# A change to a kernel

A Trainium2 kernel in raw Bass. Each change is traced through the code before it is run; then its result is given, and at the end why.

## The inputs

From the reference program:

~~~python
kernel_name = 'mk_flamingo_gated_d1_seqx_r4_84fd6c'
~~~

The reference program's inputs, by name, type and shape:

~~~text
x: float32 [4, 1024, 256]
ctx_768: float32 [4, 77, 192]
g_xattn: float32 [1]
g_ffn: float32 [1]
L0_xattn_ln1_g: float32 [256]
L0_xattn_ln1_b: float32 [256]
L0_xattn_ln2_g: float32 [192]
L0_xattn_ln2_b: float32 [192]
L0_xattn_Wq: float32 [256, 256]
L0_xattn_bq: float32 [256]
L0_xattn_Wk: float32 [192, 256]
L0_xattn_bk: float32 [256]
L0_xattn_Wv: float32 [192, 256]
L0_xattn_bv: float32 [256]
L0_xattn_Wo: float32 [256, 256]
L0_xattn_bo: float32 [256]
L0_ffn_gate_w: float32 [256, 8]
L0_ffn_gate_b: float32 [8]
L0_ffn_w1: float32 [8, 256, 1024]
L0_ffn_b1: float32 [8, 1024]
L0_ffn_w2: float32 [8, 1024, 256]
L0_ffn_b2: float32 [8, 256]
~~~

## The kernel

This version passes the check below. Parts that the changes do not touch are left out, as marked.

~~~python
import concourse.bass as bass
from concourse import mybir
from contextlib import ExitStack
def gated_attention_and_routed_experts(
    nc, x, ctx_768, g_xattn, g_ffn, ln1_g, ln1_b, ln2_g, ln2_b, Wq, bq, Wk, bk, Wv, bv, Wo, bo,
    gate_w, gate_b, w1, b1, w2, b2, out,
):
    F32, F16, I32, U32 = mybir.dt.float32, mybir.dt.float16, mybir.dt.int32, mybir.dt.uint32
    ALU = mybir.AluOpType
    ACT = mybir.ActivationFunctionType
    AX = mybir.AxisListType
    ds = bass.ds
    P = 128
    B, L, D = x.shape
    _, LC, DC = ctx_768.shape
    E, _, H = w1.shape
    KO = 2
    T = L // P
    NT = B * T
    ND = D // P
    NH = H // P
# ... lines 22 to 26 left out
    PS = HT * P
    S = (KO * B * L + E * (PS - 1)) // PS
    SP = HT * S + 2
# ... lines 30 to 35 stand in the diff
    U = 4
    LOOPS = (S - 3) // U
    HC = 512 // PS
    NHB = NH // HC
    assert ND == 2 and NBLK == 2 and B * L == 4096 and LC <= P and NC <= 512
    xrows = nc.dram_tensor("xrows", (B * L + P, XW), F32, kind="Internal").ap()
    sums = nc.dram_tensor("sums", (B * L + P, D), F32, kind="Internal").ap()
    with ExitStack() as ctx:
        def sb(name, shape, dt=F32):
            return ctx.enter_context(nc.sbuf_tensor(name, shape, dt))
        def sem(name):
            return ctx.enter_context(nc.semaphore(name))
        bank = [ctx.enter_context(nc.psum_tensor(f"bank{i}", [P, 512], F32)) for i in range(8)]
        w1h = sb("w1h", [P, E * ND * H], F16)
        w1l = sb("w1l", [P, E * ND * H], F16)
        w2h = sb("w2h", [P, E * NH * D], F16)
        w2l = sb("w2l", [P, E * NH * D], F16)
        RAW = ND * H + NH * D
        pool0 = sb("pool0", [P, 2 * RAW])
        raw = [pool0[:, i * RAW:(i + 1) * RAW] for i in range(2)]
# ... lines 56 to 75 left out
        ones = sb("ones", [P, P])
        ones16 = sb("ones16", [P, P], F16)
        zero16 = sb("zero16", [P, P], F16)
        before16 = sb("before16", [P, P], F16)
        iotaR = sb("iotaR", [P, P], F16)
        iotaJ = sb("iotaJ", [P, E * JE], F16)
        iota_e = sb("iota_e", [P, E])
# ... lines 83 to 93 left out
        tg = sb("tg", [P, 2])
# ... lines 95 to 99 left out
        gbr = sb("gbr", [P, E])
# ... lines 101 to 129 left out
        xb = [sb(f"xb{i}", [P, T, D]) for i in range(1)]
        xext = sb("xext", [P, T, XW])
        xhat = [xext[:, i, 0:D] for i in range(T)]
# ... lines 133 to 139 left out
        mv = sb("mv", [P, T, 2])
        vv = sb("vv", [P, T])
        rs = sb("rs", [P, T])
# ... lines 143 to 146 left out
        lg = sb("lg", [P, T, E])
        lgd = sb("lgd", [P, T, E])
        ex = sb("ex", [P, T, E])
        mx = sb("mx", [P, T, 8])
        ix = sb("ix", [P, T, 8], U32)
        ixf = sb("ixf", [P, KO, T])
        oh = sb("oh", [P, KO, T, E])
        msk = sb("msk", [P, T, E])
        msk16 = sb("msk16", [P, T, E], F16)
        gs = sb("gs", [P, T])
        gr = sb("gr", [P, T])
        ge = sb("ge", [P, T, E])
        macc = sb("macc", [P, E], F16)
        msum = sb("msum", [P, E])
        ohp = sb("ohp", [P, KO * T, E])
        lp = sb("lp", [P, KO * T])
        lpi = sb("lpi", [P, KO * T], I32)
        ri = sb("ri", [P, KO * T], I32)
        ji = sb("ji", [P, KO * T], I32)
        rf = sb("rf", [P, KO * T])
        jf = sb("jf", [P, KO * T])
# ... lines 168 to 174 stand in the diff
        bnd = sb("bnd", [P, 2])
        bnd2 = sb("bnd2", [P, 2], I32)
        sclr = sb("sclr", [P, 2])
        scl = sb("scl", [P, 2])
        gg = sb("gg", [P, 1])
        b1raw = sb("b1raw", [P, E * NH])
# ... lines 181 to 204 left out
        s_const = sem("s_const")
        s_zrow = sem("s_zrow")
        s_zst = sem("s_zst")
# ... lines 208 to 215 left out
        s_b1k = sem("s_b1k")
# ... lines 217 to 246 left out
        s_rs = sem("s_rs")
        s_nm = sem("s_nm")
        s_xhat = sem("s_xhat")
# ... lines 250 to 262 left out
        s_xn = sem("s_xn")
        s_t2 = sem("s_t2")
        s_xnT = sem("s_xnT")
        s_lg = sem("s_lg")
        s_lgb = sem("s_lgb")
        s_mx8 = sem("s_mx8")
        s_ix = sem("s_ix")
        s_ixf = sem("s_ixf")
        s_lgd = sem("s_lgd")
        s_ex = sem("s_ex")
        s_oh = sem("s_oh")
        s_msk = sem("s_msk")
        s_m16 = sem("s_m16")
        s_gs = sem("s_gs")
        s_gr = sem("s_gr")
        s_gtg = sem("s_gtg")
# ... lines 279 to 285 stand in the diff
        s_lpi = sem("s_lpi")
        s_ri = sem("s_ri")
        s_ji = sem("s_ji")
        s_rf = sem("s_rf")
        s_cf = sem("s_cf")
# ... lines 291 to 296 stand in the diff
        s_nrm = sem("s_nrm")
        s_nrmc = sem("s_nrmc")
        s_bnd = sem("s_bnd")
# ... lines 300 to 341 left out
        g_turn = sem("g_turn")
# ... lines 343 to 346 left out
        s_raw = [sem(f"s_raw{k}") for k in range(EB)]
        g_xg = [sem(f"g_xg{u}") for u in range(U)]
        def tile_tokens(ap, b):
            return ap[ds(b * L, L), :].rearrange("(p i) d -> p i d", p=P)
# ... lines 351 to 354 left out
        def some(count):
            return not (isinstance(count, int) and count <= 0)
# ... lines 357 to 360 left out
        def _(sp):
            def row(ap, n):
                return ap.rearrange("(a n) -> a n", a=1).to_broadcast([P, n])
            sp.dma_start(ctx_s[0:LC, :, :], ctx_768.rearrange("b l d -> l b d")).then_inc(s_ctx, 16)
            sp.dma_start(ln2r[:, 0, :], row(ln2_g, DC)).then_inc(s_ctx, 16)
            sp.dma_start(ln2r[:, 1, :], row(ln2_b, DC)).then_inc(s_ctx, 16)
            for j, g in enumerate((g_xattn, g_ffn)):
                sp.dma_start(gates_in[:, j:j + 1], row(g, 1)).then_inc(s_small, 16)
            sp.dma_start(bor, row(bo, D)).then_inc(s_small, 16)
            sp.dma_start(gbr[:], row(gate_b, E)).then_inc(s_small, 16)
            with nc.allow_non_contiguous_dma(reason="columns of small vectors"):
                for dst, src in ((ln1c[:, 0:ND], ln1_g), (ln1c[:, ND:2 * ND], ln1_b), (bqc[:], bq),
                                 (bkc[:], bk), (bvc[:], bv)):
                    sp.dma_start(dst, src.rearrange("(c p) -> p c", p=P)).then_inc(s_small, 16)
            for dst, src in ((Wk_s, Wk), (Wv_s, Wv)):
                sp.dma_start(dst[:, 0, :], src[0:P, :]).then_inc(s_w, 16)
                sp.dma_start(dst[0:DC2, 1, :], src[P:DC, :]).then_inc(s_w, 16)
            for dst, src in ((Wq_s, Wq), (Wo_s, Wo), (gw_s, gate_w)):
                sp.dma_start(dst[:], src.rearrange("(c p) n -> p c n", p=P)).then_inc(s_w, 16)
            sp.dma_start(b1row, b1.rearrange("e (c p) -> (e c) p", p=P)).then_inc(s_b1, 16)
            sp.dma_start(xb[0][:], tile_tokens(x_rows, 0)).then_inc(s_x, 16)
            def load_x(b):
                sp.dma_start(xb[0][:], tile_tokens(x_rows, b)).then_inc(s_x, 16)
            def load_expert(b, k):
                sp.dma_start(raw[k][:, 0:ND * H].rearrange("p (c h) -> p c h", c=ND),
                             w1_v[:, ds((b * EB + k) * ND, ND), :]).then_inc(s_raw[k], 16)
                sp.dma_start(raw[k][:, ND * H:].rearrange("p (c h) -> p c h", c=NH),
                             w2_v[:, ds((b * EB + k) * NH, NH), :]).then_inc(s_raw[k], 16)
                sp.dma_start(b2s[:, ds((b * EB + k) * D, D)],
                             b2[ds(b * EB + k, 1), :].to_broadcast([P, D])).then_inc(s_raw[k], 16)
            def store_x1(b):
# ... lines 392 to 399 stand in the diff
            load_expert(0, 0)
            load_expert(0, 1)
            def next_batch(b):
                store_x1(b)
# ... lines 404 to 412 stand in the diff
            with sp.Fori(1, B - 1) as b:
# ... lines 414 to 426 stand in the diff
            g.memset(xext[:, 0, :], 0.0).then_inc(s_zrow, 1)
            g.memset(ident[:], 0.0).then_inc(s_const, 1)
            g.memset(ones[:], 1.0).then_inc(s_const, 1)
            g.memset(incl[:], 1.0).then_inc(s_const, 1)
            g.memset(own_e[:], 1.0).then_inc(s_const, 1)
            g.memset(ones16[:], 1.0).then_inc(s_const, 1)
            g.memset(zero16[:], 0.0).then_inc(s_const, 1)
# ... lines 434 to 439 stand in the diff
                   allow_small_or_imprecise_dtypes=True).then_inc(s_const, 1)
            g.iota(iota_e[:], [[1, E]], base=0, channel_multiplier=0,
                   allow_small_or_imprecise_dtypes=True).then_inc(s_const, 1)
            g.iota(iota_s[:], [[1, SP]], base=0, channel_multiplier=0,
                   allow_small_or_imprecise_dtypes=True).then_inc(s_const, 1)
            hb_ = B // 2
            g.iota(tokv[:, 0:hb_ * T], [[L, hb_], [1, T]], base=-B * L // 2, channel_multiplier=T,
                   allow_small_or_imprecise_dtypes=True).then_inc(s_const, 1)
# ... lines 448 to 454 stand in the diff
                            pattern=[[1, P]], channel_multiplier=-1).then_inc(s_cst2, 1)
            g.affine_select(out=incl[:], in_=incl[:], compare_op=ALU.is_ge, fill=0.0, base=0,
                            pattern=[[1, E], [-1, E]], channel_multiplier=0).then_inc(s_cst2, 1)
# ... lines 458 to 461 left out
                            pattern=[[-P, NBLK], [JE, E]], channel_multiplier=-1).then_inc(s_cst3, 1)
            pool.wait_ge(s_mv2, 2)
            g.tensor_tensor(rs2[0:LC, :], rs2[0:LC, :], neghalf[0:LC, 0:B], ALU.pow).then_inc(s_rs2, 1)
# ... lines 465 to 474 stand in the diff
                    g.tensor_tensor(rs[:, lo:hi], vv[:, lo:hi], neghalf[:, lo:hi], ALU.pow).then_inc(s_rs3, 1)
                root(b, 1)
# ... lines 477 to 484 stand in the diff
                for h in range(HT):
                    g.tensor_copy(idx[u * HT + h][:], idx_tab[:, ds(s * HT + h, 1)]).then_inc(g_ix, 1)
                pool.wait_ge(g_ix, (s + 1) * HT)
                pool.sem_inc(g_turn)
                for h in range(HT):
                    g.indirect_dma_start(out=xg[u][:, h, :], out_offset=None, in_=xrows,
                                         in_offset=bass.IndirectOffsetOnAxis(ap=idx[u * HT + h][:, 0:1], axis=0)
                                         ).then_inc(g_xg[u], 16)
            def scatter(s, u):
                at = [idx_out[u % 2 * HT + h] for h in range(HT)]
                for h in range(HT):
                    g.tensor_copy(at[h][:], idx_tab[:, ds(s * HT + h, 1)]).then_inc(g_ix2, 1)
                pool.wait_ge(g_ix2, (s + 1) * HT)
                pool.wait_ge(g_y2, s + 1)
                for h in range(HT):
                    if some(s * HT + h):
                        pool.wait_ge(g_out, (s * HT + h) * 16)
                    pool.sem_inc(g_turn)
                    g.indirect_dma_start(out=sums, out_offset=bass.IndirectOffsetOnAxis(ap=at[h][:, 0:1], axis=0),
                                         in_=y2[u % 2][:, h, :], in_offset=None, compute_op=ALU.add).then_inc(g_out, 16)
            for s in range(U):
                gather(s, s)
            def step(s, u, i=None, last=False):
# ... lines 508 to 523 left out
        def _(act):
            a = nc.scalar
            act.wait_ge(s_small, 16 * 9)
            a.activation(tg[:], gates_in[:], ACT.Tanh).then_inc(s_tanh, 1)
# ... lines 528 to 537 left out
            a.copy(b1raw[:], bank[7][:, 0:E * NH]).then_inc(s_b1c, 1)
# ... lines 539 to 544 left out
            for c in range(ND):
                act.wait_ge(s_kq, c + 1)
# ... lines 547 to 569 stand in the diff
                    act.wait_ge(s_p2, b * T)
# ... lines 571 to 578 stand in the diff
                        act.wait_ge(s_sc, b * T + i - 1)
                    else:
                        if some(b * T):
                            act.wait_ge(s_lg, b * T)
# ... lines 583 to 604 stand in the diff
                if some(NHB * (s - 1)):
                    act.wait_ge(g_mm1, NHB * (s - 1))
                a.copy(xh[u % 2], bank[6 + u % 2][:, 0:ND * PS]).then_inc(g_xh, 1)
            def h_hi(s, u):
                for j in range(NHB):
                    act.wait_ge(g_hb, NHB * s + j + 1)
                    if some(s - 1):
                        act.wait_ge(g_mm2, s - 1)
                    a.activation(hh[u % 2][:, j * 512:(j + 1) * 512], hb[j], ACT.Relu).then_inc(g_hh, 1)
            def y_scale(s, u):
                act.wait_ge(g_y1, s + 1)
                act.wait_ge(g_q, s + 1)
                if some((s - 1) * HT * 16):
                    act.wait_ge(g_out, (s - 1) * HT * 16)
                for h in range(HT):
# ... lines 620 to 627 stand in the diff
                if not (isinstance(s, int) and s + 1 >= S):
                    h_hi(s + 1, u + 1)
# ... lines 630 to 640 left out
        def _(dve):
            v = nc.vector
            def first_norms(b):
                dve.wait_ge(s_x, (b + 1) * 16)
                for lo, hi in PARTS:
                    for i in range(lo, hi):
                        v.bn_stats(st[:, i, :], xb[0][:, i, :]).then_inc(s_st, 1)
                    dve.wait_ge(s_st, b * T + hi)
                    v.memset(tick[:], 0)
                    for i in range(lo, hi):
                        v.bn_aggr(mv[:, i, :], st[:, i, :]).then_inc(s_mv, 1)
                    dve.wait_ge(s_mv, b * T + hi)
                    v.tensor_scalar(vv[:, lo:hi], mv[:, lo:hi, 1], 1.0 + EPS, EPS * EPS, ALU.mult, ALU.add).then_inc(s_vv, 1)
# ... lines 654 to 656 left out
            dve.wait_ge(s_st2, B)
            for b in range(B):
# ... lines 659 to 665 stand in the diff
                v.tensor_scalar(ctx_s[0:LC, b, :], ctx_s[0:LC, b, :], mv2[0:LC, b, 0:1], rs2[0:LC, b:b + 1],
                                ALU.subtract, ALU.mult).then_inc(s_x2, 1)
            dve.wait_ge(s_x2, B)
            v.tensor_tensor(ctx_s[0:LC, :, :], ctx_s[0:LC, :, :],
                            ln2r[0:LC, 0:1, :].to_broadcast([LC, B, DC]), ALU.mult).then_inc(s_x2g, 1)
            dve.wait_ge(s_x2g, 1)
            v.tensor_tensor(ctx_s[0:LC, :, :], ctx_s[0:LC, :, :],
                            ln2r[0:LC, 1:2, :].to_broadcast([LC, B, DC]), ALU.add).then_inc(s_x2b, 1)
            v.tensor_copy(pnum[:], jpos_i[:]).then_inc(s_pn, 1)
            dve.wait_ge(s_pn, 1)
            v.tensor_scalar(empty[:], pnum[:], float(B * L // 2 + 1), None, ALU.add).then_inc(s_pn, 1)
# ... lines 677 to 681 left out
            v.tensor_tensor(uq[:], bank[7][:, 0:ND], bqc[:], ALU.add).then_inc(s_uc, 1)
            dve.wait_ge(s_b1c, 1)
            v.tensor_copy(b1s[:], b1raw[:]).then_inc(s_b1k, 1)
            first_norms(0)
            dve.wait_ge(s_tanh, 1)
            for b in range(B):
                dve.wait_ge(s_vo, b + 1)
                v.tensor_tensor(VO[0:LC, b * D:(b + 1) * D], bank[b % 2][0:LC, 0:D], bor[0:LC, :], ALU.add).then_inc(s_voc, 1)
            dve.wait_ge(s_voc, B)
            v.tensor_scalar(VO[0:LC, :], VO[0:LC, :], tg[0:LC, 0:1], None, ALU.mult).then_inc(s_vob, 1)
            def norms_of_expert(b, k):
                e = b * EB + k
                dve.wait_ge(s_nrm, e + 1)
# ... lines 695 to 697 left out
            def scales(b, k):
                e = b * EB + k
                dve.wait_ge(s_pow, e + 1)
                v.scalar_tensor_tensor(bnd[:, 0:1], nrm[:, 0:1], float(D) ** 0.5, nrm[:, 2:3], ALU.mult,
                                       ALU.add).then_inc(s_bnd, 1)
# ... lines 703 to 708 left out
                v.reciprocal(sclr[:], bnd2[:].bitcast(F32)).then_inc(s_sclr, 1)
# ... lines 710 to 712 left out
                v.tensor_scalar(scl[:, 0:1], sclr[:, 0:1], 2.0 ** 14, None, ALU.mult)
                v.tensor_scalar(scl[:, 1:2], sclr[:, 1:2], 2.0 ** 13, None, ALU.mult).then_inc(s_scl, 1)
            def lo_scales(b, k):
                e = b * EB + k
                dve.wait_ge(s_scl, e + 1)
                v.tensor_tensor(gg[:], scl[:, 0:1], scl[:, 1:2], ALU.mult).then_inc(s_gg, 1)
                v.tensor_scalar(b1s[:, ds(e * NH, NH)], b1s[:, ds(e * NH, NH)], scl[:, 0:1], None, ALU.mult).then_inc(s_b1e, 1)
                dve.wait_ge(s_gg, e + 1)
                v.reciprocal(inv[:, ds(e, 1)], gg[:]).then_inc(s_inve, 1)
                v.tensor_scalar(b2s[:, ds(e * D, D)], b2s[:, ds(e * D, D)], gg[:], None, ALU.mult).then_inc(s_b2e, 1)
            def lo_piece(b, k, n, pieces=T):
                e = b * EB + k
                j, m = divmod(n, pieces // 2)
                wh, wl, size = ((w1h, w1l, ND * H), (w2h, w2l, NH * D))[j]
                w = size // (pieces // 2)
                if m == 0:
                    dve.wait_ge(s_hi1, 2 * e + j + 1)
                ins = v.scalar_tensor_tensor(wl[:, ds(e * size + m * w, w)],
                                             raw[k][:, j * ND * H + m * w:j * ND * H + (m + 1) * w], scl[:, j:j + 1],
                                             wh[:, ds(e * size + m * w, w)], ALU.mult, ALU.subtract)
                if n == pieces - 1:
                    ins.then_inc(s_lo, 1)
            def lo_parts(b, k):
# ... lines 736 to 741 stand in the diff
                    v.tensor_tensor(ohp[:, k * T:(k + 1) * T, :], oh[:, k, :, :],
                                    bank[4][:, 128:128 + T * E].rearrange("p (t e) -> p t e", t=T), ALU.mult).then_inc(s_ohp, 1)
                dve.wait_ge(s_ohp, 2 * (b + 1))
                v.tensor_reduce(lp[:], ohp[:], AX.X, ALU.add).then_inc(s_lp, 1)
                v.tensor_reduce(msum[:], msk[:].rearrange("p t e -> p e t"), AX.X, ALU.add).then_inc(s_msum, 1)
# ... lines 747 to 749 left out
                v.tensor_tensor(macc[:], macc[:], msum[:], ALU.add).then_inc(s_macc, 1)
# ... lines 751 to 754 left out
                v.tensor_copy(rf[:], ri[:]).then_inc(s_rf, 1)
# ... lines 756 to 758 left out
                v.scalar_tensor_tensor(cf[:], ixf[:].rearrange("p k t -> p (k t)"), float(JE), jf[:], ALU.mult,
                                       ALU.add).then_inc(s_cf, 1)
                dve.wait_ge(s_cf, b + 1)
# ... lines 762 to 770 stand in the diff
            def residual(b, i):
                dve.wait_ge(s_o, b * T + i + 1)
                v.scalar_tensor_tensor(xb[0][:, i, :], bank[2 + i % 2][:, 0:D], rsum[:, i:i + 1], xb[0][:, i, :],
                                       ALU.mult, ALU.add).then_inc(s_x1, 1)
            def stats3(b, i):
                dve.wait_ge(s_x1, b * T + i + 1)
                v.bn_stats(st[:, i, :], xb[0][:, i, :]).then_inc(s_st3, 1)
                if i == PARTS[0][1] - 1:
                    variance3(b, 0)
            def variance3(b, f):
                lo, hi = PARTS[f]
                dve.wait_ge(s_st3, b * T + hi)
                v.memset(tick[:], 0)
                for i in range(lo, hi):
                    v.bn_aggr(mv[:, i, :], st[:, i, :]).then_inc(s_mv3, 1)
                dve.wait_ge(s_mv3, b * T + hi)
# ... lines 787 to 813 stand in the diff
                dve.wait_ge(s_pr, (b + 1) * T)
                v.reciprocal(rsum[:], psum_p[:]).then_inc(s_rsum, 1)
# ... lines 816 to 831 left out
                for i in range(T):
                    for f, (lo, hi) in enumerate(PARTS):
                        if i == lo:
                            dve.wait_ge(s_rs3, NPT * b + f + 1)
                    v.tensor_scalar(xext[:, i, 0:D], xb[0][:, i, :], mv[:, i, 0:1], rs[:, i:i + 1], ALU.subtract,
                                    ALU.mult).then_inc(s_xn, 1)
# ... lines 838 to 880 stand in the diff
            dve.wait_ge(s_cnt, 1)
            v.tensor_scalar(ntf[:], bank[5][:, 0:E], float(PS - 1), None, ALU.add).then_inc(s_r1, 1)
# ... lines 883 to 890 left out
            v.tensor_tensor(cum, incl[:], ntf[:].rearrange("p (a e) -> p a e", a=1).to_broadcast([P, E, E]),
                            ALU.mult).then_inc(s_r2, 1)
            dve.wait_ge(s_r2, 1)
            v.tensor_reduce(endf[:], cum, AX.X, ALU.add).then_inc(s_r3, 1)
            dve.wait_ge(s_r3, 1)
            v.tensor_tensor(begf[:], endf[:], ntf[:], ALU.subtract).then_inc(s_r4, 1)
            dve.wait_ge(s_r4, 1)
            dve.wait_ge(s_cst3, 1)
            for j, src in enumerate((begf, ntf)):
                v.tensor_tensor(pick[:, j, :, :], own_e[:], src[:].rearrange("p (a e) -> p a e", a=1).to_broadcast(
                    [P, NBLK, E]), ALU.mult).then_inc(s_r5, 1)
            dve.wait_ge(s_r5, 2)
            v.tensor_reduce(picked[:], pick, AX.X, ALU.add).then_inc(s_r6, 1)
            dve.wait_ge(s_r6, 1)
            v.tensor_scalar(tgt[:], picked[:, 0, :], jpos[:, 0:1], None, ALU.add).then_inc(s_r7, 1)
            v.tensor_scalar(bad[:], picked[:, 1, :], jpos[:, 0:1], 1000.0, ALU.is_le, ALU.mult).then_inc(s_r7, 1)
            dve.wait_ge(s_r7, 2)
            v.tensor_tensor(tgv[:], tgt[:], bad[:], ALU.add).then_inc(s_r8, 1)
# ... lines 909 to 937 left out
            def x_lo(s, u, i=None):
                e = dve.value_load(eid[0:1, ds(s * HT, 1)], min_val=0, max_val=E - 1)
                if some(s - 3):
                    dve.wait_ge(g_y2, s - 3)
                dve.wait_ge(g_xg[u % U], (turn_of(s, u, i) + 1) * HT * 16)
                v.tensor_tensor(q[u % U][:], xg[u % U][:, :, ds(e + D, 1)].rearrange("p h a -> p (h a)"),
                                inv[:, ds(e, 1)].to_broadcast([P, HT]), ALU.mult).then_inc(g_q, 1)
                dve.wait_ge(g_xh, s + 1)
                v.tensor_tensor(xl[u % 2], bank[6 + u % 2][:, 0:ND * PS], xh[u % 2], ALU.subtract).then_inc(g_xl, 1)
            def h_parts(s, u, first=False):
                e = dve.value_load(eid[0:1, ds(s * HT, 1)], min_val=0, max_val=E - 1)
                pb = u % 2
                for j in range(NHB):
# ... lines 951 to 953 left out
                    v.tensor_tensor(hb[j].rearrange("p (c t) -> p c t", c=HC),
                                    bank[j][:, :].rearrange("p (c t) -> p c t", c=HC),
                                    b1s[:, ds(e * NH + HC * j, HC)].rearrange("p (c a) -> p c a", a=1).to_broadcast([P, HC, PS]),
                                    ALU.add).then_inc(g_hb, 1)
                for j in range(NHB):
                    dve.wait_ge(g_hh, NHB * s + j + 1)
                    v.scalar_tensor_tensor(hl[pb][:, j * 512:(j + 1) * 512], hb[j], 0.0, hh[pb][:, j * 512:(j + 1) * 512],
                                           ALU.max, ALU.subtract).then_inc(g_hl, 1)
            def y_sum(s, u, i=None):
                e = dve.value_load(eid[0:1, ds(s * HT, 1)], min_val=0, max_val=E - 1)
                if some(s - 1):
                    dve.wait_ge(g_y2, s - 1)
                dve.wait_ge(g_mm2, s + 1)
                v.tensor_tensor(y1[u % 2], bank[4 + u % 2][:, :].rearrange("p (h d) -> p h d", h=HT),
# ... lines 968 to 975 stand in the diff
                if not (isinstance(s, int) and s + 1 >= S):
                    h_parts(s + 1, u + 1)
# ... lines 978 to 986 left out
        def _(pe):
# ... lines 988 to 1006 left out
            t.transpose(bank[7][:, 0:E * NH], b1row, ident[0:E * NH, 0:E * NH]).then_inc(s_b1T, 1)
# ... lines 1008 to 1037 left out
            pe.wait_ge(s_kqc, ND)
            def norms(b, k):
                e = b * EB + k
# ... lines 1041 to 1053 stand in the diff
                    pe.wait_ge(ready, b * T + i + 1)
                    if some(b * T + i - 1 if i >= 2 else b * T):
                        pe.wait_ge(free, b * T + i - 1 if i >= 2 else b * T)
                    for c in range(ND):
                        mm = t.transpose(bank[i % 2][:, c * P:(c + 1) * P], src[:, c * P:(c + 1) * P], ident[:])
                    mm.then_inc(done, 1)
                def scores(i):
# ... lines 1061 to 1063 left out
                    else:
                        if some(b * T):
                            pe.wait_ge(s_x1, b * T)
                    o = bank[2 + i % 2][:, 0:LC]
                    for c in range(ND):
                        t.matmul(o, xT[i % 2][:, c, :], KQ[c][:, ds(b * LC, LC)], start=c == 0, stop=False)
                    t.matmul(o, ones[0:1, :], cst[0:1, ds(b * LC, LC)], start=False, stop=True).then_inc(s_sc, 1)
                if some(b * T):
                    pe.wait_ge(s_xnT, b * T)
# ... lines 1073 to 1080 stand in the diff
                norms(b, 0)
                def attend(i):
                    pe.wait_ge(s_prT, b * T + i + 1)
# ... lines 1084 to 1087 left out
                    t.matmul(bank[2 + i % 2][:, 0:D], prT[i % 2][0:LC, :], VO[0:LC, ds(b * D, D)], start=True,
# ... lines 1089 to 1099 left out
                def logits(i):
                    pe.wait_ge(s_xnT, b * T + i + 1)
                    if i == 0:
                        if some(2 * b):
# ... lines 1104 to 1107 left out
                    mm.then_inc(s_lg, 1)
                pe.wait_ge(s_prT, (b + 1) * T)
                for i in range(T):
                    turn(xext[:, i, :], i, s_xn, s_t2, s_xnT)
# ... lines 1112 to 1130 stand in the diff
                mm = t.matmul(bank[6 + k][:, 0:P], zero16[:], zero16[:], start=False, stop=True)
            mm.then_inc(s_ltt, 1)
            pe.wait_ge(s_macc, B)
            t.matmul(bank[5][:, 0:E], ones16[:], macc[:], start=True, stop=True).then_inc(s_cnt, 1)
# ... lines 1135 to 1141 left out
            def turn_rows(s, u, i=None):
                pe.wait_ge(g_xg[u % U], (turn_of(s, u, i) + 1) * HT * 16)
                if some(s - 1):
                    pe.wait_ge(g_xl, s - 1)
                for c in range(ND):
                    for h in range(HT):
                        mm = t.transpose(bank[6 + u % 2][:, c * PS + h * P:c * PS + (h + 1) * P],
                                         xg[u % U][:, h, c * P:(c + 1) * P], ident[:])
                mm.then_inc(g_T, 1)
            def expert_of(s):
                return pe.value_load(eid[0:1, ds(s * HT, 1)], min_val=0, max_val=E - 1)
            def hidden(s, u, e):
                pb = u % 2
                pe.wait_ge(g_xl, s + 1)
                for j in range(NHB):
                    if some(NHB * (s - 1) + j + 1):
                        pe.wait_ge(g_hb, NHB * (s - 1) + j + 1)
                    for c2 in range(HC):
                        c = HC * j + c2
                        o = bank[j][:, c2 * PS:(c2 + 1) * PS]
                        for dc in range(ND):
                            at = ds(e * (ND * H) + (dc * H + c * P), P)
# ... lines 1164 to 1166 left out
                            mm = t.matmul(o, w1l[:, at], xh[pb][:, xs], start=False, stop=dc == ND - 1)
                    mm.then_inc(g_mm1, 1)
            def output(s, u, e):
                pb = u % 2
                if some(s - 1):
                    pe.wait_ge(g_y1, s - 1)
                pe.wait_ge(g_hl, NHB * (s + 1))
                for h in range(HT):
                    o = bank[4 + pb][:, h * D:(h + 1) * D]
                    for c in range(NH):
                        at = ds(e * (NH * D) + c * D, D)
                        hs = slice(c * PS + h * P, c * PS + (h + 1) * P)
                        t.matmul(o, hh[pb][:, hs], w2h[:, at], start=c == 0, stop=False)
                        t.matmul(o, hh[pb][:, hs], w2l[:, at], start=False, stop=False)
# ... lines 1181 to 1188 stand in the diff
                after = None
                if not (isinstance(s, int) and s + 1 >= S):
                    after = expert_of(s + 1)
# ... lines 1192 to 1226 left out
~~~

## The check

Each version is built for the chip and then run in the instruction-level simulator with its race detector on. The run must end, and the outputs must be finite and agree with the reference within bounds. A version can fail by a data race, a semaphore race, a deadlock, NaN or inf, wrong values, a read of memory that it has not written, or a refusal by the build. The simulator fills memory that was never written with NaN and refuses most reads of bytes that still belong to an earlier tile.

## Change 1, to the kernel above

~~~diff
--- before.py
+++ after.py
@@ -30,6 +30,8 @@
     XW = D + E
     PARTS = ((0, T // 2), (T // 2, T))
     NPT = len(PARTS)
+    LAG = 3
+    HOTS = [range(3 * i, KO * T if i == T - LAG - 1 else 3 * i + 3) for i in range(T - LAG)]
     EPS = 1e-5
     SCALE = float(Wq.shape[1]) ** -0.5
     EB = E // B
@@ -168,7 +170,7 @@
         cf = sb("cf", [P, KO * T])
         Roh = [sb(f"Roh{i}", [P, P], F16) for i in range(2)]
         Joh = [sb(f"Joh{i}", [P, E * JE], F16) for i in range(2)]
-        ssq = sb("ssq", [P, 4])
+        ssq = sb("ssq", [P, 6])
         tick = sb("tick", [P, 1])
         bsq = sb("bsq", [P, NH])
         nrm = sb("nrm", [P, 3])
@@ -279,7 +281,8 @@
         s_ge = sem("s_ge")
         s_gx = sem("s_gx")
         s_outd = sem("s_outd")
-        s_xrd = sem("s_xrd")
+        s_xrx = sem("s_xrx")
+        s_xrg = sem("s_xrg")
         s_pos = sem("s_pos")
         s_ohp = sem("s_ohp")
         s_lp = sem("s_lp")
@@ -291,6 +294,7 @@
         s_msum = sem("s_msum")
         s_macc = sem("s_macc")
         s_R = sem("s_R")
+        s_J = sem("s_J")
         s_inv = sem("s_inv")
         s_ltt = sem("s_ltt")
         s_ssq = sem("s_ssq")
@@ -392,8 +396,11 @@
                 sp.wait_ge(s_x1, (b + 1) * T)
                 sp.dma_start(tile_tokens(sums, b), xb[0][:]).then_inc(s_outd, 16)
             def store_rows(b):
+                sp.wait_ge(s_xn, (b + 1) * T)
+                sp.dma_start(tile_tokens(xrows, b)[:, :, 0:D], xext[:, :, 0:D]).then_inc(s_xrx, 16)
+            def store_gates(b):
                 sp.wait_ge(s_gx, b + 1)
-                sp.dma_start(tile_tokens(xrows, b), xext[:]).then_inc(s_xrd, 16)
+                sp.dma_start(tile_tokens(xrows, b)[:, :, D:XW], xext[:, :, D:XW]).then_inc(s_xrg, 16)
             sp.wait_ge(s_zrow, 1)
             sp.dma_start(xrows[B * L:B * L + P, :], xext[:, 0, :]).then_inc(s_zst, 16)
             sp.dma_start(sums[B * L:B * L + P, :], xext[:, 0, 0:D]).then_inc(s_zst, 16)
@@ -404,9 +411,10 @@
                 sp.wait_ge(s_outd, (b + 1) * 16)
                 sp.wait_ge(s_xn, (b + 1) * T)
                 load_x(b + 1)
+                store_rows(b)
                 sp.wait_ge(s_lo, 2 * b + 1)
                 load_expert(b + 1, 0)
-                store_rows(b)
+                store_gates(b)
                 sp.wait_ge(s_lo, 2 * b + 2)
                 load_expert(b + 1, 1)
             next_batch(0)
@@ -414,13 +422,15 @@
                 next_batch(b)
             store_x1(B - 1)
             store_rows(B - 1)
+            store_gates(B - 1)
             sp.wait_ge(g_out, S * HT * 16)
             for b in range(B):
                 sp.dma_start(out_rows[b * L:(b + 1) * L, :].rearrange("(p r) d -> p (r d)", p=P),
                              sums[b * L:(b + 1) * L, :].rearrange("(p r) d -> p (r d)", p=P)).then_inc(s_final, 16)
             sp.wait_ge(s_final, B * 16)
             sp.wait_ge(s_outd, B * 16)
-            sp.wait_ge(s_xrd, B * 16)
+            sp.wait_ge(s_xrx, B * 16)
+            sp.wait_ge(s_xrg, B * 16)
         @block.gpsimd
         def _(pool):
             g = nc.gpsimd
@@ -434,6 +444,7 @@
             g.memset(neghalf[:], -0.5).then_inc(s_const, 1)
             g.memset(half[:], 0.5).then_inc(s_const, 1)
             g.memset(macc[:], 0.0).then_inc(s_const, 1)
+            g.memset(ssq[:], 0.0).then_inc(s_const, 1)
             g.iota(iotaR[:], [[1, P]], base=0, channel_multiplier=0,
                    allow_small_or_imprecise_dtypes=True).then_inc(s_const, 1)
             g.iota(iotaJ[:], [[1, E * JE]], base=0, channel_multiplier=0,
@@ -448,7 +459,7 @@
             g.iota(tokv[:, hb_ * T:], [[L, hb_], [1, T]], base=1, channel_multiplier=T,
                    allow_small_or_imprecise_dtypes=True).then_inc(s_const, 1)
             g.iota(jpos_i[:], [[0, 1]], base=0, channel_multiplier=1).then_inc(s_const, 1)
-            pool.wait_ge(s_const, 16)
+            pool.wait_ge(s_const, 17)
             g.affine_select(out=ident[:], in_=ident[:], compare_op=ALU.not_equal, fill=1.0, base=0,
                             pattern=[[-1, P]], channel_multiplier=1).then_inc(s_cst2, 1)
             g.affine_select(out=before16[:], in_=ones16[:], compare_op=ALU.is_ge, fill=0.0, base=-1,
@@ -465,10 +476,30 @@
             def root(b, k):
                 pool.wait_ge(s_nrmc, b * EB + k + 1)
                 g.tensor_tensor(nrm[:], nrm[:], half[:, 0:1].to_broadcast([P, 3]), ALU.pow).then_inc(s_pow, 1)
+            def place_hots(b):
+                pool.wait_ge(s_cf, b + 1)
+                for n in range(KO * T):
+                    if n >= 2:
+                        pool.wait_ge(s_inv, b * KO * T + n - 1)
+                    if n != 1:
+                        pool.sem_inc(g_turn)
+                    g.tensor_scalar(Roh[n % 2][:], iotaR[:], rf[:, n:n + 1], None, ALU.is_equal).then_inc(s_R, 1)
             def norms(b):
                 for f, (lo, hi) in enumerate(PARTS):
                     pool.wait_ge(s_vv, NPT * b + f + 1)
                     g.tensor_tensor(rs[:, lo:hi], vv[:, lo:hi], neghalf[:, lo:hi], ALU.pow).then_inc(s_rs, 1)
+                    if f == 0:
+                        pool.wait_ge(s_zst, 32)
+                        if some(b * 16):
+                            pool.wait_ge(s_xrx, b * 16)
+                            pool.wait_ge(s_t2, b * T)
+                    pool.wait_ge(s_rs, NPT * b + f + 1)
+                    pool.sem_inc(g_turn)
+                    for i in range(lo, hi):
+                        g.tensor_scalar(xhat[i], xb[0][:, i, :], mv[:, i, 0:1], rs[:, i:i + 1], ALU.subtract,
+                                        ALU.mult).then_inc(s_xhat, 1)
+                if not isinstance(b, int):
+                    place_hots(b - 1)
                 root(b, 0)
                 for f, (lo, hi) in enumerate(PARTS):
                     pool.wait_ge(s_vv3, NPT * b + f + 1)
@@ -477,8 +508,10 @@
             norms(0)
             with pool.Fori(1, B) as b:
                 norms(b)
+            place_hots(B - 1)
             pool.wait_ge(s_idx, 1)
-            pool.wait_ge(s_xrd, B * 16)
+            pool.wait_ge(s_xrx, B * 16)
+            pool.wait_ge(s_xrg, B * 16)
             pool.wait_ge(s_outd, B * 16)
             pool.wait_ge(s_zst, 32)
             def gather(s, u):
@@ -547,23 +580,30 @@
                 a.activation(KQ[c][:], bank[4 + c][:, 0:NC], ACT.Copy, scale=ln1s[:, c:c + 1]).then_inc(s_kqc, 1)
             act.wait_ge(s_cp, 1)
             a.mul(cst[:], bank[6][0:1, 0:NC], SCALE).then_inc(s_cc, 1)
-            def squares(b, k):
-                act.wait_ge(s_raw[k], (b + 1) * 48)
-                if some(b * EB + k):
-                    act.wait_ge(s_nrm, b * EB + k)
-                if k == 0:
-                    act.wait_ge(s_b1k, 1)
-                for j, junk in enumerate((w1l, w2l)):
-                    src = raw[k][:, j * ND * H:(j + 1) * ND * H]
-                    a.activation(junk[:, ds((b * EB + k) * ND * H, ND * H)], src, ACT.Square, accum_out=ssq[:, j:j + 1])
-                a.activation(bsq[:], b1raw[:, ds((b * EB + k) * NH, NH)], ACT.Square,
-                             accum_out=ssq[:, 2:3]).then_inc(s_ssq, 1)
+            def squares(b, k, part):
+                e = b * EB + k
+                if part == 0:
+                    act.wait_ge(s_raw[k], (b + 1) * 48)
+                    if some(e):
+                        act.wait_ge(s_nrm, e)
+                    if k == 0:
+                        act.wait_ge(s_b1k, 1)
+                j, m = part % 2, part // 2
+                n = ND * H // 2
+                a.activation((w1l, w2l)[j][:, ds(e * 2 * n + m * n, n)],
+                                   raw[k][:, (2 * j + m) * n:(2 * j + m + 1) * n], ACT.Square,
+                                   accum_out=ssq[:, 3 * m + j:3 * m + j + 1])
+                if part == 3:
+                    a.activation(bsq[:], b1raw[:, ds(e * NH, NH)], ACT.Square, accum_out=ssq[:, 2:3]).then_inc(s_ssq, 1)
             def hi_parts(b, k):
                 act.wait_ge(s_scl, b * EB + k + 1)
                 a.activation(w1h[:, ds((b * EB + k) * ND * H, ND * H)], raw[k][:, 0:ND * H], ACT.Copy,
                              scale=scl[:, 0:1]).then_inc(s_hi1, 1)
                 a.activation(w2h[:, ds((b * EB + k) * NH * D, NH * D)], raw[k][:, ND * H:], ACT.Copy,
                              scale=scl[:, 1:2]).then_inc(s_hi1, 1)
+            def gate_exp(b):
+                act.wait_ge(s_lgd, b + 1)
+                a.activation(ex[:], lgd[:], ACT.Exp).then_inc(s_ex, 1)
             def softmax_exp(b, i):
                 act.wait_ge(s_nm, b * T + i + 1)
                 if some(b * T):
@@ -571,8 +611,7 @@
                 a.activation(pr[i], bank[2 + i % 2][:, 0:LC], ACT.Exp, bias=nms[:, i:i + 1],
                              accum_out=psum_p[:, i:i + 1]).then_inc(s_pr, 1)
             def batch(b):
-                if not isinstance(b, int):
-                    squares(b, 0)
+                last = None if isinstance(b, int) else b - 1
                 for i in range(T):
                     act.wait_ge(s_t1, b * T + i + 1)
                     if i >= 2:
@@ -583,22 +622,28 @@
                     a.copy(xT[i % 2][:], bank[i % 2][:, 0:ND * P].rearrange("p (c t) -> p c t", c=ND)).then_inc(s_xT, 1)
                     if i >= 2:
                         softmax_exp(b, i - 2)
+                    if last is not None:
+                        if i == 1:
+                            gate_exp(last)
+                        if i in (2, 3, 4, 5):
+                            squares(b, 0, i - 2)
                 softmax_exp(b, T - 2)
                 softmax_exp(b, T - 1)
                 hi_parts(b, 0)
-                squares(b, 1)
+                for part in range(4):
+                    squares(b, 1, part)
                 for i in range(T):
                     act.wait_ge(s_t2, b * T + i + 1)
                     if i >= 2:
                         act.wait_ge(s_lg, b * T + i - 1)
                     a.copy(xT[i % 2][:], bank[i % 2][:, 0:ND * P].rearrange("p (c t) -> p c t", c=ND)).then_inc(s_xnT, 1)
-                act.wait_ge(s_lgd, b + 1)
-                a.activation(ex[:], lgd[:], ACT.Exp).then_inc(s_ex, 1)
                 hi_parts(b, 1)
-            squares(0, 0)
+            for part in range(4):
+                squares(0, 0, part)
             batch(0)
             with act.Fori(1, B) as b:
                 batch(b)
+            gate_exp(B - 1)
             act.wait_ge(s_lo, 2 * B)
             def x_hi(s, u):
                 act.wait_ge(g_T, s + 1)
@@ -620,8 +665,8 @@
                     ins = a.activation(y2[u % 2][:, h, :], y1[u % 2][:, h, :], ACT.Copy, scale=q[u % U][:, h:h + 1])
                 ins.then_inc(g_y2, 1)
             x_hi(0, 0)
+            x_hi(1, 1)
             h_hi(0, 0)
-            x_hi(1, 1)
             def step(s, u, i=None):
                 if not (isinstance(s, int) and s + 2 >= S):
                     x_hi(s + 2, u)
@@ -659,7 +704,7 @@
                 ins = v.bn_aggr(mv2[0:LC, b, :], st2[0:LC, b, :])
             ins.then_inc(s_mv2, 1)
             dve.wait_ge(s_mv2, 1)
-            dve.wait_ge(s_const, 16)
+            dve.wait_ge(s_const, 17)
             v.tensor_scalar(rs2[0:LC, :], mv2[0:LC, :, 1], EPS, None, ALU.add).then_inc(s_mv2, 1)
             dve.wait_ge(s_rs2, 1)
             for b in range(B):
@@ -736,6 +781,44 @@
                 lo_scales(b, k)
                 for n in range(2):
                     lo_piece(b, k, n, 2)
+            def choices(b):
+                dve.wait_ge(s_lg, (b + 1) * T)
+                v.tensor_tensor(lg[:], bank[4][:, 0:T * E].rearrange("p (t e) -> p t e", t=T),
+                                gbr[:].rearrange("p (a e) -> p a e", a=1).to_broadcast([P, T, E]), ALU.add).then_inc(s_lgb, 1)
+                dve.wait_ge(s_lgb, b + 1)
+                v.memset(tick[:], 0)
+                for i in range(T):
+                    v.max(mx[:, i, :], lg[:, i, :]).then_inc(s_mx8, 1)
+                dve.wait_ge(s_mx8, (b + 1) * T)
+                v.memset(tick[:], 0)
+                for i in range(T):
+                    v.max_index(ix[:, i, :], mx[:, i, :], lg[:, i, :]).then_inc(s_ix, 1)
+                v.tensor_tensor(lgd[:], lg[:], mx[:, :, 0:1].to_broadcast([P, T, E]), ALU.subtract).then_inc(s_lgd, 1)
+                dve.wait_ge(s_ix, (b + 1) * T)
+                v.tensor_copy(ixf[:].rearrange("p k t -> p t k"), ix[:, :, 0:KO]).then_inc(s_ixf, 1)
+                dve.wait_ge(s_ixf, b + 1)
+                for k in range(KO):
+                    v.tensor_tensor(oh[:, k, :, :], iota_e[:].rearrange("p (a e) -> p a e", a=1).to_broadcast([P, T, E]),
+                                    ixf[:, k, :].rearrange("p (t a) -> p t a", a=1).to_broadcast([P, T, E]),
+                                    ALU.is_equal).then_inc(s_oh, 1)
+                dve.wait_ge(s_oh, 2 * (b + 1))
+                v.tensor_tensor(msk[:], oh[:, 0, :, :], oh[:, 1, :, :], ALU.add).then_inc(s_msk, 1)
+                dve.wait_ge(s_msk, b + 1)
+                v.tensor_copy(msk16[:], msk[:]).then_inc(s_m16, 1)
+            def gates(b):
+                dve.wait_ge(s_ex, b + 1)
+                v.tensor_reduce(gs[:], ex[:], AX.X, ALU.add).then_inc(s_gs, 1)
+                v.tensor_tensor(ge[:], ex[:], msk[:], ALU.mult).then_inc(s_ge, 1)
+                dve.wait_ge(s_gs, b + 1)
+                v.reciprocal(gr[:], gs[:]).then_inc(s_gr, 1)
+                dve.wait_ge(s_gr, b + 1)
+                v.tensor_scalar(gr[:], gr[:], tg[:, 1:2], None, ALU.mult).then_inc(s_gtg, 1)
+                dve.wait_ge(s_gtg, b + 1)
+                dve.wait_ge(s_ge, b + 1)
+                if some(b * 16):
+                    dve.wait_ge(s_xrg, b * 16)
+                v.tensor_tensor(xext[:, :, D:XW], ge[:], gr[:].rearrange("p (t a) -> p t a", a=1).to_broadcast([P, T, E]),
+                                ALU.mult).then_inc(s_gx, 1)
             def places(b):
                 dve.wait_ge(s_pos, b + 1)
                 for k in range(KO):
@@ -762,9 +845,8 @@
             def one_hots(b, n):
                 if n >= 2:
                     dve.wait_ge(s_inv, b * KO * T + n - 1)
-                v.tensor_scalar(Roh[n % 2][:], iotaR[:], rf[:, n:n + 1], None, ALU.is_equal)
                 v.tensor_scalar(Joh[n % 2][:], iotaJ[:], cf[:, n:n + 1], tokv[:, ds(b * T + n % T, 1)],
-                                ALU.is_equal, ALU.mult).then_inc(s_R, 1)
+                                ALU.is_equal, ALU.mult).then_inc(s_J, 1)
             def row_max(b, i):
                 dve.wait_ge(s_sc, b * T + i + 1)
                 v.tensor_reduce(nms[:, i:i + 1], bank[2 + i % 2][:, 0:LC], AX.X, ALU.max, negate=True).then_inc(s_nm, 1)
@@ -787,27 +869,25 @@
                 v.tensor_scalar(vv[:, lo:hi], mv[:, lo:hi, 1], EPS, None, ALU.add).then_inc(s_vv3, 1)
             def batch(b):
                 last = None if isinstance(b, int) else b - 1
-                if last is not None:
+                if last is None:
+                    for i in range(2, T):
+                        row_max(b, i - 2)
+                else:
                     first_norms(b)
+                    choices(last)
+                    gates(last)
+                    row_max(b, 0)
                     places(last)
+                    row_max(b, 1)
                     lo_scales(last, 1)
-                for i in range(T):
-                    if i == 0:
-                        dve.wait_ge(s_zst, 32)
-                        if some(b * 16):
-                            dve.wait_ge(s_xrd, b * 16)
-                    for f, (lo, hi) in enumerate(PARTS):
-                        if i == lo:
-                            dve.wait_ge(s_rs, NPT * b + f + 1)
-                    v.tensor_scalar(xhat[i], xb[0][:, i, :], mv[:, i, 0:1], rs[:, i:i + 1], ALU.subtract,
-                                    ALU.mult).then_inc(s_xhat, 1)
-                    if last is not None:
-                        one_hots(last, 2 * i)
-                        one_hots(last, 2 * i + 1)
-                    if i >= 2:
-                        row_max(b, i - 2)
-                    if last is not None:
-                        lo_piece(last, 1, i)
+                    for i in range(LAG, T):
+                        for n in HOTS[i - LAG]:
+                            one_hots(last, n)
+                        if i > LAG:
+                            row_max(b, i - 2)
+                        lo_piece(last, 1, i - LAG)
+                    for n in range(T - LAG, T):
+                        lo_piece(last, 1, n)
                 row_max(b, T - 2)
                 row_max(b, T - 1)
                 norms_of_expert(b, 0)
@@ -838,43 +918,11 @@
                 norms_of_expert(b, 1)
                 lo_parts(b, 0)
                 scales(b, 1)
-                dve.wait_ge(s_lg, (b + 1) * T)
-                v.tensor_tensor(lg[:], bank[4][:, 0:T * E].rearrange("p (t e) -> p t e", t=T),
-                                gbr[:].rearrange("p (a e) -> p a e", a=1).to_broadcast([P, T, E]), ALU.add).then_inc(s_lgb, 1)
-                dve.wait_ge(s_lgb, b + 1)
-                v.memset(tick[:], 0)
-                for i in range(T):
-                    v.max(mx[:, i, :], lg[:, i, :]).then_inc(s_mx8, 1)
-                dve.wait_ge(s_mx8, (b + 1) * T)
-                v.memset(tick[:], 0)
-                for i in range(T):
-                    v.max_index(ix[:, i, :], mx[:, i, :], lg[:, i, :]).then_inc(s_ix, 1)
-                v.tensor_tensor(lgd[:], lg[:], mx[:, :, 0:1].to_broadcast([P, T, E]), ALU.subtract).then_inc(s_lgd, 1)
-                dve.wait_ge(s_ix, (b + 1) * T)
-                v.tensor_copy(ixf[:].rearrange("p k t -> p t k"), ix[:, :, 0:KO]).then_inc(s_ixf, 1)
-                dve.wait_ge(s_ixf, b + 1)
-                for k in range(KO):
-                    v.tensor_tensor(oh[:, k, :, :], iota_e[:].rearrange("p (a e) -> p a e", a=1).to_broadcast([P, T, E]),
-                                    ixf[:, k, :].rearrange("p (t a) -> p t a", a=1).to_broadcast([P, T, E]),
-                                    ALU.is_equal).then_inc(s_oh, 1)
-                dve.wait_ge(s_oh, 2 * (b + 1))
-                v.tensor_tensor(msk[:], oh[:, 0, :, :], oh[:, 1, :, :], ALU.add).then_inc(s_msk, 1)
-                dve.wait_ge(s_msk, b + 1)
-                v.tensor_copy(msk16[:], msk[:]).then_inc(s_m16, 1)
-                dve.wait_ge(s_ex, b + 1)
-                v.tensor_reduce(gs[:], ex[:], AX.X, ALU.add).then_inc(s_gs, 1)
-                v.tensor_tensor(ge[:], ex[:], msk[:], ALU.mult).then_inc(s_ge, 1)
-                dve.wait_ge(s_gs, b + 1)
-                v.reciprocal(gr[:], gs[:]).then_inc(s_gr, 1)
-                dve.wait_ge(s_gr, b + 1)
-                v.tensor_scalar(gr[:], gr[:], tg[:, 1:2], None, ALU.mult).then_inc(s_gtg, 1)
-                dve.wait_ge(s_gtg, b + 1)
-                dve.wait_ge(s_ge, b + 1)
-                v.tensor_tensor(xext[:, :, D:XW], ge[:], gr[:].rearrange("p (t a) -> p t a", a=1).to_broadcast([P, T, E]),
-                                ALU.mult).then_inc(s_gx, 1)
             batch(0)
             with dve.Fori(1, B) as b:
                 batch(b)
+            choices(B - 1)
+            gates(B - 1)
             places(B - 1)
             for n in range(KO * T):
                 one_hots(B - 1, n)
@@ -968,8 +1016,8 @@
                                 b2s[:, ds(e * D, D)].rearrange("p (a d) -> p a d", a=1).to_broadcast([P, HT, D]),
                                 ALU.add).then_inc(g_y1, 1)
             x_lo(0, 0)
+            x_lo(1, 1)
             h_parts(0, 0, first=True)
-            x_lo(1, 1)
             def step(s, u, i=None):
                 if not (isinstance(s, int) and s + 2 >= S):
                     x_lo(s + 2, u + 2, i)
@@ -1041,13 +1089,26 @@
                 pe.wait_ge(s_ssq, e + 1)
                 if some(e):
                     pe.wait_ge(s_nrmc, e)
-                t.matmul(bank[5][:, 0:3], ones[:], ssq[:, 0:3], start=True, stop=True).then_inc(s_nrm, 1)
+                t.matmul(bank[5][:, 0:3], ones[:], ssq[:, 0:3], start=True, stop=False)
+                t.matmul(bank[5][:, 0:3], ones[:], ssq[:, 3:6], start=False, stop=True).then_inc(s_nrm, 1)
             def invert(b, n):
                 pe.wait_ge(s_R, b * KO * T + n + 1)
+                pe.wait_ge(s_J, b * KO * T + n + 1)
                 for k in range(NBLK):
                     mm = t.matmul(bank[6 + k][:, 0:P], Joh[n % 2][:, k * P:(k + 1) * P], Roh[n % 2][:], start=False,
                                   stop=False)
                 mm.then_inc(s_inv, 1)
+            def positions(b):
+                pe.wait_ge(s_m16, b + 1)
+                pe.wait_ge(s_lgb, b + 1)
+                if some(b):
+                    pe.wait_ge(s_macc, b)
+                pos = bank[4][:, 128:128 + T * E].rearrange("p (t e) -> p t e", t=T)
+                t.matmul(pos, before16[:], msk16[:], start=True, stop=False)
+                for j in range(1, T):
+                    t.matmul(pos[:, j:T, :], ones16[:], msk16[:, 0:T - j, :], start=False, stop=False)
+                t.matmul(pos, ones16[:], macc[:].rearrange("p (a e) -> p a e", a=1).to_broadcast([P, T, E]),
+                         start=False, stop=True).then_inc(s_pos, 1)
             def batch(b):
                 last = None if isinstance(b, int) else b - 1
                 def turn(src, i, ready, done, free):
@@ -1073,8 +1134,11 @@
                 for i in range(T):
                     turn(xhat[i], i, s_xhat, s_t1, s_xT)
                     if last is not None:
-                        invert(last, 2 * i)
-                        invert(last, 2 * i + 1)
+                        if i == 2:
+                            positions(last)
+                        if i >= LAG:
+                            for n in HOTS[i - LAG]:
+                                invert(last, n)
                     if i >= 1:
                         scores(i - 1)
                 scores(T - 1)
@@ -1112,19 +1176,10 @@
                     if i >= 1:
                         logits(i - 1)
                 logits(T - 1)
-                pe.wait_ge(s_m16, b + 1)
-                pe.wait_ge(s_lgb, b + 1)
-                if some(b):
-                    pe.wait_ge(s_macc, b)
-                pos = bank[4][:, 128:128 + T * E].rearrange("p (t e) -> p t e", t=T)
-                t.matmul(pos, before16[:], msk16[:], start=True, stop=False)
-                for j in range(1, T):
-                    t.matmul(pos[:, j:T, :], ones16[:], msk16[:, 0:T - j, :], start=False, stop=False)
-                t.matmul(pos, ones16[:], macc[:].rearrange("p (a e) -> p a e", a=1).to_broadcast([P, T, E]),
-                         start=False, stop=True).then_inc(s_pos, 1)
             batch(0)
             with pe.Fori(1, B) as b:
                 batch(b)
+            positions(B - 1)
             for n in range(KO * T):
                 invert(B - 1, n)
             for k in range(NBLK):
@@ -1181,8 +1236,8 @@
                         mm = t.matmul(o, hl[pb][:, hs], w2h[:, at], start=False, stop=c == NH - 1)
                 mm.then_inc(g_mm2, 1)
             turn_rows(0, 0)
+            turn_rows(1, 1)
             hidden(0, 0, expert_of(0))
-            turn_rows(1, 1)
             def step(s, u, e, i=None):
                 if not (isinstance(s, int) and s + 2 >= S):
                     turn_rows(s + 2, u + 2, i)
~~~

### Trace

1. Hunks in order.
 - Constants: LAG and HOTS are added.
 - `ssq` grows from 4 to 6 columns.
 - Semaphores: s_xrd is split into s_xrx and s_xrg, and s_J is new.
 - SP: the row store is split into columns 0:D and D:XW; the store of 0:D moves up to right after load_x(b+1), and the gate store stays after load_expert(b+1, 0).
 - Pool: it gains the ssq memset, the xhat computation and the Roh one-hots. The s_const wait becomes 17.
 - ACT: squares are cut into 4 parts, and the gate exp moves into the next batch at i == 1. In the expert phase x_hi(1) goes before h_hi(0).
 - DVE: `choices` and `gates` move into the next batch. xhat and Roh leave this engine, and x_lo(1) goes before h_parts(0).
 - PE: norms becomes two matmuls, `positions` moves to i == 2 of the next batch, inverts follow HOTS, and turn_rows(1) goes before hidden(0).

2. Shapes. `bank[4][:, 128:128 + T * E]`, `v.max` over E and B*L = 4096 with EB = 2 raw buffers suggest B=4, L=1024, T=8, E=8. HOTS has T-LAG = 5 entries: 0-2, 3-5, 6-8, 9-11 and range(12, 16). All 16 are covered once. Low pieces are i-LAG = 0..4 in the loop, then 5, 6, 7, so eight in all; piece 7 carries s_lo. Row maxima with last set are 0, 1, then 2..5 for i=4..7, then 6 and 7. With last None they are 0..5, then 6 and 7. Counts of s_nm stay at T per batch.

3. Does s_const really reach 17? Memsets are ident, ones, incl, own_e, ones16, zero16, neghalf, half, macc, ssq, which is 10. Iotas are iotaR, iotaJ, iota_e, iota_s, tokv twice, jpos_i, which is 7. The total is 17, as both changed waits ask.

4. ssq contents. Part 0 (j=0, m=0) writes column 0 and part 1 writes column 1. Part 2 (j=0, m=1) writes column 3, part 3 column 4, and bsq column 2. Column 5 is the memset zero. The first matmul takes 0:3 with start=True, and the second takes 3:6 with start=False on the same bank and columns, so it adds where the first set the bits. The sums are 0+3, 1+4 and 2+5, as needed. Source slices (2j+m)*n with n = ND*H/2 cover raw exactly, because NH*D equals ND*H. Could the ACT write race the memset? Part 0 of squares(0,0) waits s_b1k, which DVE raises after `dve.wait_ge(s_const, 17)`, so the memset comes first. Rewriting ssq waits s_nrm, raised by the second matmul, so that holds as well.

5. xhat on Pool. The rs write is waited: `pool.wait_ge(s_rs, NPT * b + f + 1)`. mv and xb come through s_vv, which DVE raises after waiting s_mv, itself after s_x. What about overwriting xext? For b >= 1 Pool waits s_xrx b*16 (row store of b-1 complete) and s_t2 b*T (PE transposes complete). For b=0 it waits s_zst 32, so the zero-row stores have read xext[:, 0, :]. DVE's second-norm write to xext follows s_rs3, which Pool raises after these waits. It also follows s_x1, s_o and the PE transpose of that xhat. Residual writes to xb[i] wait s_o, likewise after xhat i. mv is rewritten only after s_st3 of the part, therefore after its xhat readers.

6. Gate columns. DVE dropped its own s_zst wait, yet gates(0) writes xext[:, 0, D:XW], which the zero store reads. DVE has by then passed s_rs3 of batch 0, raised by Pool after s_zst 32, so this is ordered. Later batches wait s_xrg last*16 before the write, so the old gate store has finished. Pool's xhat and DVE's gates can now run together, on columns 0:D against D:XW: disjoint bytes within each row. Both DMAs have a contiguous last dimension and write disjoint DRAM columns. Gathers wait both semaphores at B*16.

7. Roh on Pool, with b=1, last=0. Pool waits s_cf 1. DVE writes rf before cf in `places`; whether it waits s_rf there is in left-out lines 756-758. For n=2 Pool waits s_inv 1, meaning invert 0 has read Roh[0]. n=15 waits s_inv 14, which is invert 13. At the next batch, s_cf 2 must imply that inverts 14 and 15 are done. DVE passed row_max(b, 6) on s_sc b*T+7, issued by PE after invert 15, and matmuls complete in order. The same fact protects Joh, and protects rf from an early rewrite while Pool reads it. PE waits both s_R and s_J, each raised by one engine, so no threshold is met by mixed increments.

8. Would the new placement deadlock?
 - SP in next_batch(0): load_x(1) and store_rows(0) are issued before any wait on the gates. The s_lo 1 wait is met by lo_parts(0,0) in DVE batch 0. store_gates(0) waits s_gx 1, from batch 1 of DVE.
 - DVE batch 1: first_norms needs s_x 32, already issued. choices(0) needs s_lg 8, which is met. gates(0) needs s_ex 1, from ACT at i=1 after s_t1 10. PE turns 0 and 1 need xhat, and Pool emits all xhat before place_hots. That side proceeds.
 - row_max(1,0) needs scores(0), at PE i=1. places needs s_pos, after turn(2), which needs s_xT 9. row_max(1,1) needs scores(1), which follows positions at i=2.
 - Middle trip i=4: PE turn(4) needs s_xT 11. ACT's i=2 copy waits s_sc 9, then softmax_exp(0) has s_nm 9. Inverts 3-5 pair with DVE one_hots 3-5 and Pool's n=3-5. row_max(2) needs scores(2), issued at PE i=3.
 - Last trip i=7: inverts 12-15, then scores 6 and 7, then DVE row_max 6 and 7. No cycle appears.
 - Pool reaches root(b,0) after place_hots. DVE's norms_of_expert comes after its last one_hots, so the orders agree.
 - ACT squares at i=2..5 wait s_raw[0] 96, loaded before store_gates(0). The raw[1] load waits s_lo 2, after DVE piece 7; squares(b, 1) comes later still.

9. Bank 4. positions(last) starts a group at columns 128 and clears the bank's bits, but waits s_lgb, so the logits have been read. Logits of b must not be written into bank 4 while DVE reads pos. PE's guard begins `if some(2 * b):` with its wait in left-out lines; the value fits s_ohp, and DVE reaches those reads before attention anyway: logits(0) needs s_xnT, from s_xn, which DVE issues behind `dve.wait_ge(s_ohp, 2 * (b + 1))` in places. That closes it without the hidden line. macc is read by positions and rewritten only after s_pos.

10. lgd, ex and msk reuse. ACT writes ex only after s_lgd of the new choices, which DVE issues after gates of the previous batch waited on s_gs and s_ge. msk16 is rewritten after places passed s_pos. After the loop, each engine has its tail: choices, gates, places, gate_exp, positions, place_hots, store_gates. All are present.

11. Expert prologue. turn_rows(1,1) writes bank 7 after g_xg[1], gathered after s_idx. x_hi(1) waits g_T 2; the g_mm1 threshold is 0, so it is skipped. x_lo(1) waits g_xh 2. Nothing there depends on hidden(0). xh, xl, hh, hl, y1 and y2 alternate by u % 2, and xg, idx and q go by U.

12. Operands of the new Pool instructions are SBUF only: xb, mv, rs, xext, iotaR, rf, Roh, ssq. tensor_scalar with [P,1] pointers there is new; of the on-chip memories the Trainium skill bars only PSUM for GpSimd. The extra `pool.sem_inc(g_turn)` calls matter only if something waits on g_turn. No printed line does, though unseen lines could. Each Q7 core reads only its own partitions.

13. Weighing. No certain fault was found. The riskiest new access is Pool's write of xhat into xext while the row store and transposes of the previous batch may be live. It is closed by `pool.wait_ge(s_xrx, b * 16)` with `pool.wait_ge(s_t2, b * T)`. What remains is the hidden s_rf wait and the detector's view of interleaved columns. The forecast is a pass.

Verdict before the run: it passes the check (chance of passing: 82 in 100).

### Result

The version passed the check.

## Why change 1 passed

A near version failed with a data race:

~~~text
RaceCondition: Single-core race (core 0)
WRITE(xext) without proper synchronization with prior op READ(xext) which is PE instruction #102, but this WRITE is only synchronized with PE instructions through #101.
Prior Instruction I-3695 :  PE Matmult wait:S[s_xn]>=1 out=[dt.float32@bank0_set:[[512, 128], [1, 128]]] in=[dt.float32@ident_set:[[128, 128], [1, 128]], dt.float32@xext_set:[[2112, 128], [1, 128]]] start_tensor_calc=True stop_tensor_calc=True is_transpose=True tile_size=(128, 128) tile_position=(0, 0) 
[cut]
~~~

From that version to this one:

~~~diff
--- before.py
+++ after.py
@@ -493,4 +493,5 @@
                         if some(b * 16):
                             pool.wait_ge(s_xrx, b * 16)
+                            pool.wait_ge(s_t2, b * T)
                     pool.wait_ge(s_rs, NPT * b + f + 1)
                     pool.sem_inc(g_turn)
~~~

The most fragile place is the first-norm write of `xhat[i]`, a slice of `xext`, which moves from DVE to Pool. In the passing kernel DVE wrote it in batch b only after batch b-1 had run `dve.wait_ge(s_lg, (b + 1) * T)`. PE raises `s_lg` through `logits(i)`, which waits `s_xnT`; ACT raises that after `s_t2`. So the second-norm transposes had already read `xext`.

Pool has no such history. Its wait on `s_xrx` proves that the row store finished, but not that PE's second-norm transposes did: `store_rows` waits `s_xn`, not PE. The near version had that wait alone. Its message reports a WRITE(xext) against a PE transpose of `xext` into bank0 carrying `wait:S[s_xn]>=1`, with the write ordered only through PE #101 and not #102. This fits `turn(xext[:, i, :], i, s_xn, s_t2, s_xnT)` in batch 0. The writer is not printed; likely it is Pool's `g.tensor_scalar(xhat[i], ...)` of batch 1.

The only differing line, `pool.wait_ge(s_t2, b * T)`, waits for all T second-norm turns of each earlier batch, where each turn is ND = 2 transposes and raises `s_t2` once after the second: a count of 8 for b = 1. The rule, that an engine must wait for another engine's read before overwriting its bytes, comes from the message. The Trainium skill's overview agrees that engines are ordered only by semaphores.

On a chip. No chip run of this version is shown, and a pass in the simulator leaves that open.

The trace in hindsight. The forecast was right. Step 5 decided it: it names both waits, and step 13 again picks this write as the riskiest. The counts hold: `s_const` 17, sixteen one-hots over five HOTS ranges, eight low pieces, `s_inv` 14 for n = 15. The message's stride 2112 = 8 * 264 supports the T = 8 guessed in step 2, with D = 256 and E = 8. Step 7 left the `rf` wait in left-out lines, step 9 met a hidden PE wait but closed without it, and step 12 rested on unseen users of `g_turn`. The pass settles these doubts, and step 13's about interleaved columns, for the checker only.

To carry over. When a write into a shared buffer moves to another engine, list the reads that the old engine's earlier waits covered, and check that the new engine's waits cover each reader, directly or through other engines: here the zero-row stores through `s_zst`, the row store through `s_xrx` and the second-norm PE transposes through `s_t2`.
